# A change to a kernel

A Trainium2 kernel in raw Bass. Each change is traced through the code before it is run; then its result is given, and at the end why.

## The inputs

The reference program's inputs, by name, type and shape:

~~~text
L0_attn_x: float32 [16, 512, 256]
L0_attn_Wr: float32 [256, 256]
L0_attn_Wk: float32 [256, 256]
L0_attn_Wv: float32 [256, 256]
L0_attn_Wo: float32 [256, 256]
L0_attn_W1: float32 [1024, 256]
L0_attn_b1: float32 [1024]
L0_attn_W2: float32 [256, 1024]
L0_attn_b2: float32 [256]
L0_attn_ln1_g: float32 [256]
L0_attn_ln1_b: float32 [256]
L0_attn_ln2_g: float32 [256]
L0_attn_ln2_b: float32 [256]
L0_ffn_We: float32 [8, 256, 256]
L0_ffn_be: float32 [8, 256]
L0_ffn_Wg: float32 [256, 8]
L0_ffn_bg: float32 [8]
~~~

## The kernel

This version passes the check below. Parts that the changes do not touch are left out, as marked.

~~~python
from contextlib import ExitStack
import concourse.bass as bass
from concourse import mybir
F32 = mybir.dt.float32
F32R = mybir.dt.float32r
U32 = mybir.dt.uint32
ALU = mybir.AluOpType
ACT = mybir.ActivationFunctionType
P = 128
B, T, D, F, E = 16, 512, 256, 1024, 8
STEPS = 16
N = STEPS * B
CHUNKS = T // STEPS
TILES = N // P
DK = D // P
FK = F // P
RKV_TILES = 3 * DK
EPS = 1e-5
THRESHOLD = 2.0
DECAY = 0.9
BATCH = 4
STATE_STEPS = STEPS + 2 * STEPS // BATCH
STATE_TAIL = BATCH
COL_H1 = RKV_TILES * B
COL_H2 = COL_H1 + FK * B
COLS = COL_H2 + DK * B
LAG_X = -2
LAG_RKV = -1
LAG_Y = 1
LAG_S = 3
LAG_Z = 5
LAG_M = 6
LAG_F = 7
LIF_BEATS = CHUNKS + 4
FIRST_STEADY = LAG_F
LAST_FULL = CHUNKS - 1 + LAG_Y
LAST_BEAT = CHUNKS - 1 + LAG_F
C_B1, C_B2, C_G1, C_BE1 = 0, FK, FK + DK, FK + 2 * DK
C_BG = C_BE1 + DK
C_IOTA = C_BG + TILES * E
C_ID = C_IOTA + E
C_G2 = C_ID + P
C_BE2 = C_G2 + D
C_BEXP = C_BE2 + TILES * D
C_ALL = C_BEXP + D
PIECE = DK * D
PIECE0 = DK * (D + E)
W1_PIECES = DK * F // PIECE
W2_PIECES = FK * D // PIECE
PIECES = W1_PIECES + W2_PIECES + E
RAW_SLOTS = 4
TERM_SLOTS = E - 2
ROW_HH, ROW_LH, ROW_HL = 0, 32, 64
STACK = ROW_HL + E
STEADY = dict(y=(0, 1, 2, 3, 4), z_sum=5, spikes_h1=7, fin_sum=5,
              gate=(6, 7, 8, 9, 10, 11, 12, 13, 14, 15, 17, 19), add_e0=(18, 22),
              ln1_sum=8, ln1_stats=(9, 9), ln1_aggr=10, ln1_norm=12, x1_low=19,
              ln2_stats=(11, 12), ln2_aggr=13, ln2_scale=(16, 17), ln2_add=19,
              ln3_stats=20, ln3_aggr=21, ln3_shift=24, x3_low=30,
              fin_add=24, fin_stats=25, fin_aggr=26, fin_shift=29)
FILL = dict(z_sum=-1, y=(-1,) * 5, spikes_h1=-1, fin_sum=-1,
            gate=(7, 8, 9, 10, 11, 16, 17, 18, 19, 20, 24, 26), add_e0=(21, 22),
            ln1_sum=4, ln1_stats=(5, 6), ln1_aggr=7, ln1_norm=12, x1_low=20,
            ln2_stats=(1, 2), ln2_aggr=3, ln2_scale=(8, 9), ln2_add=10,
            ln3_stats=11, ln3_aggr=13, ln3_shift=18, x3_low=31,
            fin_add=24, fin_stats=25, fin_aggr=26, fin_shift=31)
DRAIN = dict(z_sum=-1, y=(-1,) * 5, spikes_h1=-1, fin_sum=-1,
             gate=(-1, 0, 1, 2, 3, 4, 5, 6, 6, 7, 12, 13), add_e0=(11, 12),
             ln1_sum=-1, ln1_stats=(-1, -1), ln1_aggr=-1, ln1_norm=4, x1_low=-1,
             ln2_stats=(0, 1), ln2_aggr=2, ln2_scale=(2, 5), ln2_add=8,
             ln3_stats=9, ln3_aggr=10, ln3_shift=14, x3_low=26,
             fin_add=15, fin_stats=16, fin_aggr=17, fin_shift=22)
class Beat:
    def __init__(self, k):
        self.k = k
    @property
    def edge(self):
        return self.k < FIRST_STEADY or self.k > LAST_FULL
    @property
    def last_m(self):
        return self.k == LAST_BEAT - LAG_F + LAG_M
    @property
    def early(self):
        return self.k < FIRST_STEADY
    @property
    def dve_spikes(self):
        return FK if self.edge else 0
    def value(self, per, lag, add=0):
        return per * (self.k - lag) + add
    def has(self, lag):
        return 0 <= self.k - lag < CHUNKS + (lag == LAG_X)
    def lif(self):
        return 0 <= self.k < LIF_BEATS
    def chunk(self, lag):
        return self.value(1, lag)
    def slot(self, lag, slots):
        return (self.k - lag) % slots
    def fills(self, add=0):
        done = lambda lag: min(max(self.k - lag, 0), CHUNKS)
        return 3 * done(LAG_RKV) + 4 * done(LAG_Y) + done(LAG_S) + add
    def w2_fills(self):
        return self.fills(-4 if Beat(self.k - 1).has(LAG_Y) else 0)
    def loads(self, lag, slots):
        return 16 * ((self.k - lag) // slots + 1)
def some(n):
    return n > 0
def build(nc, x_T, x_tok, w_rkv, w_o, w_1, w_2, w_e0, w_e, consts, out):
    with ExitStack() as ctx:
        def sb(name, shape, dt=F32):
            return ctx.enter_context(nc.sbuf_tensor(name, shape, dt))
        def sem(name):
            return ctx.enter_context(nc.semaphore(name))
        wrkv_raw = sb("wrkv_raw", [P, 3, DK * D])
        wrkv_hi, wrkv_lo = sb("wrkv_hi", [P, 3, DK * D], F32R), sb("wrkv_lo", [P, 3, DK * D], F32R)
        wo = sb("wo", [P, DK, D])
        w1_hi, w1_lo = sb("w1_hi", [P, DK * F], F32R), sb("w1_lo", [P, DK * F], F32R)
        w2_hi, w2_lo = sb("w2_hi", [P, FK * D], F32R), sb("w2_lo", [P, FK * D], F32R)
        we0_hi, we0_lo = sb("we0_hi", [P, PIECE0], F32R), sb("we0_lo", [P, PIECE0], F32R)
        we_hi, we_lo = sb("we_hi", [P, E - 1, PIECE], F32R), sb("we_lo", [P, E - 1, PIECE], F32R)
        cst = sb("cst", [P, C_ALL])
        ident = cst[:, C_ID:C_ID + P]
        ln2_gain = cst[:, C_G2:C_G2 + D]
        bias_raw = cst[0:STACK, C_BEXP:C_BEXP + D]
        bias_stack = sb("bias_stack", [STACK, D], F32R)
        neg_half = sb("neg_half", [P, TILES])
        U = sb("U", [P, 2, STEPS, COLS])
        V = sb("V", [P, COLS])
        xt = sb("xt", [P, 2, DK, N])
        x_hi, x_lo = sb("x_hi", [P, DK, N], F32R), sb("x_lo", [P, DK, N], F32R)
        xa = sb("xa", [P, TILES, D])
        kv = sb("kv", [P, STEPS, DK * B])
        h = sb("h", [P, STEPS, DK * B])
        y = sb("y", [P, DK * N])
        x1n = sb("x1n", [P, TILES, D])
        x1 = sb("x1", [P, 4, DK, N])
        x1_hi, x1_lo = sb("x1_hi", [P, DK, N], F32R), sb("x1_lo", [P, DK, N], F32R)
        s1 = sb("s1", [P, FK, N], F32R)
        z = sb("z", [P, DK, N])
        xb = sb("xb", [P, TILES, D])
        w = sb("w", [P, TILES, D])
        x3 = sb("x3", [P, TILES, D])
        x3_hi, x3_lo = sb("x3_hi", [P, 2, DK, N], F32R), sb("x3_lo", [P, 2, DK, N], F32R)
        term = sb("term", [P, TERM_SLOTS, PIECE0])
        odd_sum = sb("odd_sum", [P, 2, TILES, D])
        acc = sb("acc", [P, 2, TILES, D])
        res = sb("res", [P, TILES, D])
        logit = sb("logit", [P, TILES, E])
        top = sb("top", [P, TILES, 8])
        top_at = sb("top_at", [P, TILES, 8], U32)
        top_atf = sb("top_atf", [P, TILES, 2])
        gdiff, gexp = sb("gdiff", [P, TILES]), sb("gexp", [P, TILES])
        gden, gweight = sb("gden", [P, TILES]), sb("gweight", [P, TILES, 2])
        chosen = sb("chosen", [P, TILES, 2, E])
        gate = sb("gate", [P, 2, TILES, E])
        gate_parts = sb("gate_parts", [P, TILES, STACK], F32R)
        gate_T = sb("gate_T", [STACK, TILES, P], F32R)
        stats = [sb(f"stats{i}", [P, TILES, 6]) for i in range(4)]
        mv = [sb(f"mv{i}", [P, TILES, 2]) for i in range(4)]
        veps = [sb(f"veps{i}", [P, TILES]) for i in range(4)]
        shift = [sb(f"shift{i}", [P, TILES]) for i in range(4)]
        rstd = [sb(f"rstd{i}", [P, TILES]) for i in range(4)]
        ps_proj = ctx.enter_context(nc.psum_tensor("ps_proj", [P, 2, 2, N], F32))
        ps_attn = ctx.enter_context(nc.psum_tensor("ps_attn", [P, 2, 256], F32))
        ps_zx = ctx.enter_context(nc.psum_tensor("ps_zx", [P, 2, 256], F32))
        ps_e0 = ctx.enter_context(nc.psum_tensor("ps_e0", [P, TILES, 512], F32))
        ps_e = ctx.enter_context(nc.psum_tensor("ps_e", [P, 2, TILES, D], F32))
        consts_loaded = sem("consts_loaded")
        wrkv_loaded = [sem(f"wrkv_loaded{f}") for f in range(3)]
        wrkv_hi_ready, wrkv_lo_ready = sem("wrkv_hi_ready"), sem("wrkv_lo_ready")
        x_hi_ready, x_lo_ready = sem("x_hi_ready"), sem("x_lo_ready")
        xt_lowered = sem("xt_lowered")
        bias_hi_ready, bias_lo_ready = sem("bias_hi_ready"), sem("bias_lo_ready")
        wo_loaded = sem("wo_loaded")
        raw_loaded = [sem(f"raw_loaded{i}") for i in range(RAW_SLOTS)]
        split_hi, split_lo = sem("split_hi"), sem("split_lo")
        xt_loaded = [sem("xt_loaded0"), sem("xt_loaded1")]
        xa_loaded, xb_loaded = sem("xa_loaded"), sem("xb_loaded")
        out_stored = sem("out_stored")
        vec_set, pool_set = sem("vec_set"), sem("pool_set")
        proj_filled, proj_read = sem("proj_filled"), sem("proj_read")
        lif = sem("lif")
        state_steps = sem("state_steps")
        y_steps, attn_done, ln1_steps = sem("y_steps"), sem("attn_done"), sem("ln1_steps")
        x1n_ready, x1T_done, x1_ready = sem("x1n_ready"), sem("x1T_done"), sem("x1_ready")
        x1_hi_ready, x1_lo_ready = sem("x1_hi_ready"), sem("x1_lo_ready")
        s1_ready = sem("s1_ready")
        z_ready, zT_done, xb_ready = sem("z_ready"), sem("zT_done"), sem("xb_ready")
        ln2_steps, ln3_steps = sem("ln2_steps"), sem("ln3_steps")
        x3T_done, x3_hi_ready, x3_lo_ready = sem("x3T_done"), sem("x3_hi_ready"), sem("x3_lo_ready")
        rstd_ready = [sem(f"rstd_ready{i}") for i in range(4)]
        e0_done, expert_done = sem("e0_done"), sem("expert_done")
        gate_steps, gexp_ready = sem("gate_steps"), sem("gexp_ready")
        gateT_done, gateT_ready, bias_done = sem("gateT_done"), sem("gateT_ready"), sem("bias_done")
        e0_added, term_ready = sem("e0_added"), sem("term_ready")
        first_added = sem("first_added")
        even_added, odd_added = sem("even_added"), sem("odd_added")
        fin_steps, x3_ready, res_ready = sem("fin_steps"), sem("x3_ready"), sem("res_ready")
        Y_STEPS, LN1_STEPS, LN2_STEPS, LN3_STEPS, GATE_STEPS, FIN_STEPS = 2, 6, 8, 5, 15, 7
        ADDED = 16 * (E // 2 - 1)
        GATES_DONE = 13
        def experts_of(fill):
            if fill == E - 2:
                return (E - 1,), range(TILES)
            first = 1 + 2 * (fill // TILES)
            return (first, first + 1), (fill % TILES,)
        def term_fills(e):
            return min(2 * ((e + 1) // 2), E - 1)
        def pieces_of(p):
            if p < W1_PIECES:
                s = slice(p * PIECE, (p + 1) * PIECE)
                return w_1[:, s], w1_hi[:, s], w1_lo[:, s], PIECE
            p -= W1_PIECES
            if p < W2_PIECES:
                s = slice(p * PIECE, (p + 1) * PIECE)
                return w_2[:, s], w2_hi[:, s], w2_lo[:, s], PIECE
            p -= W2_PIECES
            if p == 0:
                return w_e0, we0_hi[:, :], we0_lo[:, :], PIECE0
            return w_e[p - 1], we_hi[:, p - 1, :], we_lo[:, p - 1, :], PIECE
        def pieces_in(k):
            per = {-1: range(0, 4), 0: range(4, 8), 1: range(8, 11), 2: range(11, 14), 3: range(14, 16)}
            return per.get(k, range(0))
        def run_beats(beat):
            for k in range(LAG_X, LAST_BEAT + 1):
                beat(Beat(k))
        block = ctx.enter_context(nc.Block())
        @block.sync
        def _(sp):
            def load_xt(b):
                if some(b.value(1, LAG_X + 1)):
                    sp.wait_ge(x_lo_ready, b.value(1, LAG_X + 1))
                s = b.slot(LAG_X, 2)
                sp.dma_start(xt[:, s], x_T[b.chunk(LAG_X)]).then_inc(xt_loaded[s], 16)
            def beat(b):
                if b.has(LAG_X):
                    load_xt(b)
                if b.k == LAG_X:
                    for f in range(3):
                        sp.dma_start(wrkv_raw[:, f, :], w_rkv[f]).then_inc(wrkv_loaded[f], 16)
                    sp.dma_start(cst[:], consts).then_inc(consts_loaded, 16)
                    sp.dma_start(wo[:], w_o).then_inc(wo_loaded, 16)
                for p in pieces_in(b.k):
                    src, _, _, n = pieces_of(p)
# ... lines 244 to 257 left out
        def _(pe):
            def split_product(dst, parts):
                mm, n = None, 3 * len(parts)
                i = 0
                for a_hi, a_lo, b_hi, b_lo in parts:
                    for lhs, rhs in ((a_hi, b_hi), (a_lo, b_hi), (a_hi, b_lo)):
                        mm = pe.matmul(dst, lhs, rhs, start=(i == 0), stop=(i == n - 1))
                        i += 1
                return mm
            def proj_bank(b, fill):
                if some(b.fills(fill - 1)):
                    pe.wait_ge(proj_read, b.fills(fill - 1))
                return b.fills(fill) % 2
            def rkv(b, f):
                if f == 0:
                    pe.wait_ge(x_lo_ready, b.value(1, LAG_RKV, 1))
                if b.k == LAG_RKV:
                    pe.wait_ge(wrkv_lo_ready, f + 1)
                bank = proj_bank(b, f)
                for e in range(2):
                    def cols(k):
                        c = k * D + e * P
                        return slice(c, c + P)
                    mm = split_product(ps_proj[:, bank, e, :],
                                       [(wrkv_hi[:, f, cols(k)], wrkv_lo[:, f, cols(k)], x_hi[:, k, :], x_lo[:, k, :])
                                        for k in range(DK)])
                mm.then_inc(proj_filled, 1)
            def attn(b):
                pe.wait_ge(y_steps, b.value(Y_STEPS, LAG_Y, Y_STEPS))
                if some(b.value(DK, LAG_Y)):
                    pe.wait_ge(x1_ready, b.value(DK, LAG_Y))
                if some(b.value(1, LAG_M)):
                    pe.wait_ge(gateT_ready, b.value(1, LAG_M))
                for j in range(TILES):
                    for k in range(DK):
                        mm = pe.matmul(ps_attn[:, j, :], y[:, k * N + j * P:k * N + (j + 1) * P],
                                       wo[:, k, :], start=(k == 0), stop=(k == DK - 1))
                mm.then_inc(attn_done, 1)
            def transpose4(dst, src_tile, done):
                for i in range(2):
                    for j in range(2):
                        mm = pe.transpose(dst[:, i, j * P:(j + 1) * P], src_tile(i, j), ident)
                mm.then_inc(done, 1)
            def x1_T(b):
                pe.wait_ge(x1n_ready, b.value(1, LAG_Y, 1))
                transpose4(ps_attn, lambda k, j: x1n[:, j, k * P:(k + 1) * P], x1T_done)
            def x3_T(b):
                pe.wait_ge(x3_ready, b.value(1, LAG_Z, 1))
                transpose4(ps_zx, lambda k, j: x3[:, j, k * P:(k + 1) * P], x3T_done)
            def w2(b, fill):
                bank = proj_bank(b, fill)
                pe.wait_ge(s1_ready, b.value(FK, LAG_S, FK))
                for e in range(DK):
                    for ft in range(FK):
                        for part, wp in enumerate((w2_hi, w2_lo)):
                            c = ft * D + e * P
                            mm = pe.matmul(ps_proj[:, bank, e, :], wp[:, c:c + P], s1[:, ft, :],
                                           start=(ft == 0 and part == 0), stop=(ft == FK - 1 and part == 1))
                mm.then_inc(proj_filled, 1)
            def w1(b, fill0, groups):
                for f in groups:
                    bank = proj_bank(b, fill0 + f)
                    def cols(k, e):
                        c = k * F + (2 * f + e) * P
                        return slice(c, c + P)
                    for e in range(2):
                        for k in range(DK):
# ... lines 325 to 329 left out
                        for k in range(DK):
                            if f == 0 and e == 0:
                                pe.wait_ge(x1_lo_ready, b.value(DK, LAG_Y, k + 1))
                            mm = pe.matmul(ps_proj[:, bank, e, :], w1_hi[:, cols(k, e)], x1_lo[:, k, :],
                                           start=False, stop=(k == DK - 1))
                    mm.then_inc(proj_filled, 1)
            def x3_tile(b, lag, k, j):
                s = b.slot(lag, 2)
                return x3_hi[:, s, k, j * P:(j + 1) * P], x3_lo[:, s, k, j * P:(j + 1) * P]
            def expert0(b):
                pe.wait_ge(x3_lo_ready, b.value(1, LAG_M, 1))
                if some(b.value(2, LAG_M)):
                    pe.wait_ge(e0_added, b.value(2, LAG_M))
                for j in range(TILES):
                    mm = split_product(ps_e0[:, j, 0:D + E],
                                       [(*x3_tile(b, LAG_M, k, j), we0_hi[:, k * (D + E):(k + 1) * (D + E)],
                                         we0_lo[:, k * (D + E):(k + 1) * (D + E)]) for k in range(DK)])
                mm.then_inc(e0_done, 1)
            def expert(b, fill):
                if some(b.value(E - 1, LAG_M, fill - 1)):
                    pe.wait_ge(term_ready, b.value(E - 1, LAG_M, fill - 1))
                bank = (b.slot(LAG_M, 2) * (E - 1) + fill) % 2
                experts, tiles = experts_of(fill)
                rows = slice(experts[0] - 1, experts[-1])
                for j in tiles:
                    dst = ps_e[:, bank] if len(experts) == 2 else ps_e[:, bank, j:j + 1, :]
                    mm = split_product(dst, [(*x3_tile(b, LAG_M, k, j), we_hi[:, rows, k * D:(k + 1) * D],
                                              we_lo[:, rows, k * D:(k + 1) * D]) for k in range(DK)])
                mm.then_inc(expert_done, 1)
            def gates_T(b):
                pe.wait_ge(gate_steps, b.value(GATE_STEPS, LAG_M, GATE_STEPS))
                for j in range(TILES):
                    mm = pe.transpose(ps_attn[0:STACK, j, 0:P], gate_parts[:, j, :].bitcast(F32), ident)
                mm.then_inc(gateT_done, 1)
            def biases(b):
                pe.wait_ge(gateT_ready, b.value(1, LAG_M, 1))
                if b.has(LAG_Z):
                    pe.wait_ge(x3_lo_ready, b.value(1, LAG_Z, 1))
                if b.k == LAG_M:
                    pe.wait_ge(bias_lo_ready, 1)
                for j in range(TILES):
                    mm = pe.matmul(ps_zx[:, j, :], gate_T[:, j, :], bias_stack[:], start=True, stop=True)
                mm.then_inc(bias_done, 1)
            def z_T(b):
                pe.wait_ge(z_ready, b.value(2, LAG_Z, 2))
                if b.has(LAG_F):
                    pe.wait_ge(fin_steps, b.value(FIN_STEPS, LAG_F, 1))
                transpose4(ps_zx, lambda j, k: z[:, k, j * P:(j + 1) * P], zT_done)
            def beat(b):
# ... lines 379 to 388 left out
                if b.has(LAG_Y):
                    if b.k == LAG_Y:
                        pe.wait_ge(wo_loaded, 16)
                        pe.wait_ge(consts_loaded, 16)
                    attn(b)
# ... lines 394 to 443 left out
        def _(act):
            def copy(out_, in_):
                return nc.scalar.activation(out_, in_, ACT.Identity)
            def negative(out_, in_):
                return nc.scalar.activation(out_, in_, ACT.Identity, scale=-1.0)
            def to_lif(b, fill, col, tiles, bias):
                bank = b.fills(fill) % 2
                dst = U[:, (b.k + 1) % 2, :, :]
                act.wait_ge(proj_filled, b.fills(fill + 1))
                if bias is None:
                    v = dst[:, :, col:col + tiles * B].rearrange("p t (g b) -> p g t b", b=B)
                    copy(v, ps_proj[:, bank, 0:tiles, :].rearrange("p g (t b) -> p g t b", b=B)).then_inc(proj_read, 1)
                    return
                for e in range(tiles):
                    last = nc.scalar.activation(dst[:, :, col + e * B:col + (e + 1) * B],
                                                ps_proj[:, bank, e, :].rearrange("p (t b) -> p t b", b=B),
                                                ACT.Identity, bias=cst[:, bias + e:bias + e + 1])
                last.then_inc(proj_read, 1)
            def read_x1(b):
                slot = b.slot(LAG_Y, 4)
                if b.has(LAG_M) and not b.early:
                    read_expert(b, 0)
                act.wait_ge(x1T_done, b.value(1, LAG_Y, 1))
# ... lines 467 to 470 left out
                for dst, done in ((x1_hi[:], x1_hi_ready), (x1[:, slot], x1_ready)):
                    for k in range(DK):
                        nc.scalar.activation(dst[:, k, :], ps_attn[:, k, :], ACT.Identity,
                                             bias=cst[:, C_BE1 + k:C_BE1 + k + 1],
                                             scale=cst[:, C_G1 + k:C_G1 + k + 1]).then_inc(done, 1)
            def read_expert(b, fill):
# ... lines 477 to 479 left out
                for e in experts:
# ... lines 481 to 483 left out
                    elif some(b.value(ADDED, LAG_M + 1, 16 * (e // 2))):
                        act.wait_ge(odd_added if e % 2 else even_added, b.value(ADDED, LAG_M + 1, 16 * (e // 2)))
                if fill == 0:
                    act.wait_ge(gate_steps, b.value(GATE_STEPS, LAG_M, GATES_DONE))
                for e in experts:
                    for j in tiles:
                        dst = odd_sum[:, b.slot(LAG_M, 2), j, :] if e == 1 else term[:, e - 2, j * D:(j + 1) * D]
                        src = ps_e[:, bank, e - experts[0] if len(experts) == 2 else j, :]
                        last = nc.scalar.activation(dst, src, ACT.Identity,
                                                    scale=gate[:, b.slot(LAG_M, 2), j, e:e + 1])
                last.then_inc(term_ready, 1)
            def split_x(b):
                act.wait_ge(xt_loaded[b.slot(LAG_X, 2)], b.loads(LAG_X, 2))
                if b.has(LAG_RKV):
                    act.wait_ge(proj_filled, b.fills(3))
                negative(x_hi[:], xt[:, b.slot(LAG_X, 2)]).then_inc(x_hi_ready, 1)
            def low_x(b):
                act.wait_ge(xt_lowered, b.value(16, LAG_X + 1, 16))
                negative(x_lo[:], xt[:, b.slot(LAG_X, 2)]).then_inc(x_lo_ready, 1)
            def normalised(ln, dst, src):
                for j in range(TILES):
                    last = nc.scalar.activation(dst[:, j, :], src[:, j, :], ACT.Identity,
                                                bias=shift[ln][:, j:j + 1], scale=rstd[ln][:, j:j + 1])
                return last
            def read_x3(b):
                act.wait_ge(x3T_done, b.value(1, LAG_Z, 1))
                if some(b.value(E - 1, LAG_Z + 2, E - 1)):
                    act.wait_ge(expert_done, b.value(E - 1, LAG_Z + 2, E - 1))
                copy(x3_hi[:, b.slot(LAG_Z, 2)], ps_zx[:]).then_inc(x3_hi_ready, 1)
            def norm_x1(b):
                act.wait_ge(ln1_steps, b.value(LN1_STEPS, LAG_Y, LN1_STEPS))
                normalised(0, x1n, x1n).then_inc(x1n_ready, 1)
            def norm_x3(b):
                act.wait_ge(ln3_steps, b.value(LN3_STEPS, LAG_Z, LN3_STEPS))
                if b.has(LAG_M):
                    act.wait_ge(e0_added, b.value(2, LAG_M, 2))
                if some(b.value(1, LAG_Z)):
                    act.wait_ge(x3T_done, b.value(1, LAG_Z))
                normalised(2, x3, w).then_inc(x3_ready, 1)
            def beat(b):
                if b.k == LAG_M:
                    act.wait_ge(split_lo, PIECES)
                fill = 0
                if b.has(LAG_RKV):
                    if b.has(LAG_Y):
                        act.wait_ge(y_steps, b.value(Y_STEPS, LAG_Y, Y_STEPS))
                    for f in range(3):
                        to_lif(b, f, 2 * f * B, 2, None)
                    fill += 3
                if b.has(LAG_M):
                    act.wait_ge(gate_steps, b.value(GATE_STEPS, LAG_M, 7))
                    nc.scalar.activation(gexp[:], gdiff[:], ACT.Exp).then_inc(gexp_ready, 1)
                if b.has(LAG_X) and b.k > LAG_X:
                    split_x(b)
                if b.has(LAG_Y):
                    norm_x1(b)
                if b.has(LAG_Y) and b.early:
                    read_x1(b)
                if b.has(LAG_S):
                    if b.has(LAG_Z):
                        act.wait_ge(z_ready, b.value(2, LAG_Z, 2))
                    to_lif(b, fill, COL_H2, 2, C_B2)
                    fill += 1
                if b.has(LAG_Y) and not b.early:
                    read_x1(b)
                elif b.has(LAG_M) and not b.early and not b.last_m:
                    read_expert(b, 0)
                if b.has(LAG_M) and not b.early and not b.last_m:
                    read_expert(b, 1)
                if b.has(LAG_M) and b.early:
                    for part in (0, 1):
                        read_expert(b, part)
                if b.has(LAG_Z) and b.early:
                    norm_x3(b)
                if b.has(LAG_Y):
                    if b.has(LAG_S):
                        act.wait_ge(s1_ready, b.value(FK, LAG_S, FK))
                    for f in (0, 1):
                        to_lif(b, fill + f, COL_H1 + 2 * f * B, 2, C_B1 + 2 * f)
                if b.has(LAG_Z) and b.early:
                    read_x3(b)
                if b.has(LAG_M) and not b.early and not b.last_m:
                    read_expert(b, 2)
                if b.has(LAG_Y):
                    to_lif(b, fill + 2, COL_H1 + 4 * B, 2, C_B1 + 4)
                if b.has(LAG_Z) and not b.early:
                    norm_x3(b)
                if b.has(LAG_Y):
                    to_lif(b, fill + 3, COL_H1 + 6 * B, 2, C_B1 + 6)
                if b.has(LAG_M) and not b.last_m:
                    for part in ((2, 3) if b.early else (3,)):
                        read_expert(b, part)
                if b.k == LAG_RKV:
                    act.wait_ge(consts_loaded, 16)
                    copy(bias_stack[:], bias_raw).then_inc(bias_hi_ready, 1)
                    act.wait_ge(vec_set, 3)
                if b.has(LAG_Z) and not b.early:
                    read_x3(b)
                if b.has(LAG_M):
                    act.wait_ge(gateT_done, b.value(1, LAG_M, 1))
                    if some(b.value(1, LAG_M)):
                        act.wait_ge(bias_done, b.value(1, LAG_M))
                    copy(gate_T[:], ps_attn[0:STACK, :, 0:P]).then_inc(gateT_ready, 1)
                if b.k == LAG_X:
                    split_x(b)
                elif b.has(LAG_X):
                    low_x(b)
                if b.k == LAG_X:
                    for f in range(3):
                        act.wait_ge(wrkv_loaded[f], 16)
                        negative(wrkv_hi[:, f, :], wrkv_raw[:, f, :]).then_inc(wrkv_hi_ready, 1)
                if b.has(LAG_M) and not b.last_m:
                    for part in (4, 5, 6):
                        read_expert(b, part)
# ... lines 598 to 602 left out
                for p in pieces_in(b.k):
                    _, hi, _, n = pieces_of(p)
                    act.wait_ge(raw_loaded[p % RAW_SLOTS], 16 * (p // RAW_SLOTS + 1))
                    copy(hi, term[:, p % RAW_SLOTS, 0:n]).then_inc(split_hi, 1)
            run_beats(beat)
            act.wait_ge(out_stored, 16 * CHUNKS)
        @block.vector
        def _(dve):
            v = nc.vector
            def spikes_view(slot, tile, tiles):
                return U[:, slot, :, tile * B:(tile + tiles) * B]
            def lif_part(b, c0, c1):
# ... lines 615 to 617 left out
                def membrane(t):
                    if some(before + 2 * t):
                        dve.wait_ge(done, before + 2 * t)
                    v.scalar_tensor_tensor(out=U[:, s, t, c0:c1], in0=V[:, c0:c1], scalar=0.5,
                                           in1=U[:, s, t, c0:c1], op0=ALU.mult, op1=ALU.add).then_inc(done, 1)
                def reset(t):
                    dve.wait_ge(done, before + 2 * t + 1)
                    u = U[:, s, t, c0:c1]
                    v.scalar_tensor_tensor(out=V[:, c0:c1], in0=u, scalar=THRESHOLD, in1=u,
                                           op0=ALU.is_lt, op1=ALU.mult).then_inc(done, 1)
                return membrane, reset
            def after(sem_, per, lag, b, n):
                dve.wait_ge(sem_, b.value(per, lag, n))
            def z_sum(b, k):
                if k == 0:
                    if some(b.value(1, LAG_Z)):
                        dve.wait_ge(zT_done, b.value(1, LAG_Z))
                    dve.wait_ge(x1_ready, b.value(DK, LAG_Z, DK))
                s2 = U[:, (b.k - 1) % 2, :, COL_H2 + k * B:COL_H2 + (k + 1) * B]
                v.scalar_tensor_tensor(out=z[:, k, :].rearrange("p (t b) -> p t b", b=B), in0=s2,
                                       scalar=THRESHOLD,
                                       in1=x1[:, b.slot(LAG_Z, 4), k, :].rearrange("p (t b) -> p t b", b=B),
                                       op0=ALU.is_ge, op1=ALU.add).then_inc(z_ready, 1)
            def state_step(b, n):
# ... lines 642 to 654 left out
                else:
                    t = BATCH * batch + part - 2
                    if t == 0 and some(b.value(Y_STEPS, LAG_Y, Y_STEPS)):
                        dve.wait_ge(y_steps, b.value(Y_STEPS, LAG_Y, Y_STEPS))
                    op = v.scalar_tensor_tensor(out=h[:, t, :], in0=h[:, (t - 1) % STEPS, :], scalar=DECAY,
                                                in1=kv[:, t, :], op0=ALU.mult, op1=ALU.add)
                op.then_inc(state_steps, 1)
            def state_in_lif(b, slot):
                if not 0 <= b.k < CHUNKS:
                    return
                batch, part = divmod(slot - 7, 2 * BATCH)
                if slot in (2 * STEPS - 2, 2 * STEPS - 1):
                    state_step(b, STATE_STEPS - STATE_TAIL - 2 + slot - (2 * STEPS - 2))
                elif slot >= 7 and batch < STEPS // BATCH - 1 and part < 2 + BATCH:
                    state_step(b, (2 + BATCH) * batch + part)
            def y_stage(b, step):
                if step < STATE_TAIL:
                    state_step(Beat(b.k - LAG_Y), STATE_STEPS - STATE_TAIL + step)
                    return
                after(state_steps, STATE_STEPS, LAG_Y, b, STATE_STEPS)
                if some(b.value(1, LAG_Y)):
                    dve.wait_ge(attn_done, b.value(1, LAG_Y))
                for k in range(DK):
                    v.scalar_tensor_tensor(out=y[:, k * N:(k + 1) * N].rearrange("p (t b) -> p t b", b=B),
                                           in0=spikes_view((b.k - 1) % 2, k, 1), scalar=THRESHOLD,
                                           in1=h[:, :, k * B:(k + 1) * B],
                                           op0=ALU.is_ge, op1=ALU.mult).then_inc(y_steps, 1)
            def bn_stats(ln, j, src, steps):
                v.bn_stats(stats[ln][:, j, :], src).then_inc(steps, 1)
            def bn_aggr(b, ln, steps, per, lag, done):
                after(steps, per, lag, b, done)
                for j in range(TILES):
                    v.bn_aggr(mv[ln][:, j, :], stats[ln][:, j, :]).then_inc(steps, 1)
            def mean_shift(b, ln, steps, lag):
                dve.wait_ge(rstd_ready[ln], b.value(2, lag, 2))
                v.scalar_tensor_tensor(out=shift[ln][:], in0=mv[ln][:, :, 0], scalar=-1.0, in1=rstd[ln][:],
                                       op0=ALU.mult, op1=ALU.mult).then_inc(steps, 1)
            def ln1_sum(b):
                dve.wait_ge(attn_done, b.value(1, LAG_Y, 1))
                dve.wait_ge(xa_loaded, b.value(16, LAG_Y, 16))
                if some(b.value(1, LAG_Y)):
                    dve.wait_ge(x1T_done, b.value(1, LAG_Y))
                v.tensor_tensor(x1n[:], xa[:], ps_attn[:], ALU.add).then_inc(ln1_steps, 1)
            def ln2_scale(b, j):
                if j == 0 and some(b.value(1, LAG_Z)):
                    dve.wait_ge(x3_ready, b.value(1, LAG_Z))
                v.scalar_tensor_tensor(out=w[:, j, :], in0=ps_zx[:, j, :], scalar=mv[1][:, j, 0:1],
                                       in1=ln2_gain, op0=ALU.subtract, op1=ALU.mult).then_inc(ln2_steps, 1)
            def ln2_add(b, j):
                v.scalar_tensor_tensor(out=w[:, j, :], in0=w[:, j, :], scalar=rstd[1][:, j:j + 1],
                                       in1=xb[:, j, :], op0=ALU.mult, op1=ALU.add).then_inc(ln2_steps, 1)
            def x1_low(b):
                dve.wait_ge(x1_ready, b.value(DK, LAG_Y, DK))
                dve.wait_ge(x1_hi_ready, b.value(DK, LAG_Y, DK))
                if some(b.fills()):
                    dve.wait_ge(proj_filled, b.fills())
                v.tensor_tensor(x1_lo[:], x1[:, b.slot(LAG_Y, 4)], x1_hi[:].bitcast(F32),
                                ALU.subtract).then_inc(x1_lo_ready, DK)
            def x3_low(b):
                dve.wait_ge(x3_hi_ready, b.value(1, LAG_Z, 1))
                s = b.slot(LAG_Z, 2)
                if some(b.value(E - 1, LAG_Z + 2, E - 1)):
                    dve.wait_ge(expert_done, b.value(E - 1, LAG_Z + 2, E - 1))
                v.tensor_tensor(x3_lo[:, s], ps_zx[:], x3_hi[:, s].bitcast(F32),
                                ALU.subtract).then_inc(x3_lo_ready, 1)
            def gate_stage(b, step):
                gslot = b.slot(LAG_M, 2)
# ... lines 722 to 735 left out
                if step == 3:
                    chain(5)
                    v.tensor_copy(top_atf[:], top_at[:, :, 0:2]).then_inc(gate_steps, 1)
                    if some(b.value(1, LAG_M)):
                        dve.wait_ge(gexp_ready, b.value(1, LAG_M))
                    v.tensor_tensor(gdiff[:], top[:, :, 1], top[:, :, 0], ALU.subtract).then_inc(gate_steps, 1)
                if step == 4:
                    chain(6)
# ... lines 744 to 774 left out
                if step == 11:
                    chain(GATES_DONE + 1)
                    v.tensor_tensor(gate_parts[:, :, ROW_LH:ROW_LH + E], gate[:, gslot],
                                    gate_parts[:, :, 0:E].bitcast(F32), ALU.subtract).then_inc(gate_steps, 1)
            def add_e0(b, j):
                if j == 0:
                    dve.wait_ge(gate_steps, b.value(GATE_STEPS, LAG_M, GATES_DONE))
                    if some(b.value(FIN_STEPS, LAG_M + 1)):
                        dve.wait_ge(fin_steps, b.value(FIN_STEPS, LAG_M + 1))
                v.scalar_tensor_tensor(out=acc[:, b.slot(LAG_M, 2), j, :], in0=ps_e0[:, j, 0:D],
                                       scalar=gate[:, b.slot(LAG_M, 2), j, 0:1], in1=x3[:, j, :],
                                       op0=ALU.mult, op1=ALU.add).then_inc(e0_added, 1)
            def add_expert(b, fill):
# ... lines 788 to 794 left out
                for n, e in enumerate(experts):
                    if n > 0:
                        dve.wait_ge(first_added, fill + 1)
                    for j in tiles:
                        src = ps_e[:, bank, n if len(experts) == 2 else j, :]
                        op = v.scalar_tensor_tensor(out=total[:, j, :], in0=src,
                                                    scalar=gate[:, b.slot(LAG_M, 2), j, e:e + 1], in1=total[:, j, :],
# ... lines 802 to 830 left out
                        bn_stats(3, j, res[:, j, :], fin_steps)
                if step == 3:
                    bn_aggr(b, 3, fin_steps, FIN_STEPS, LAG_F, 4)
                if step == 4:
                    mean_shift(b, 3, fin_steps, LAG_F)
            def split_weights(b, slot):
                if slot >= 0 and slot % 8 == 5 and slot // 8 < len(pieces_in(b.k - 1)):
                    p = pieces_in(b.k - 1)[slot // 8]
                    _, hi, lo, n = pieces_of(p)
                    dve.wait_ge(split_hi, p + 1)
                    v.tensor_tensor(lo, term[:, p % RAW_SLOTS, 0:n], hi.bitcast(F32),
                                    ALU.subtract).then_inc(split_lo, 1)
            def side(b, slot):
                split_weights(b, slot)
                state_in_lif(b, slot)
                at = STEADY if not b.edge else FILL if b.k < FIRST_STEADY else DRAIN
                if b.has(LAG_Z):
                    if slot == at["z_sum"]:
                        z_sum(b, 0)
                        z_sum(b, 1)
                if b.has(LAG_Y):
                    for step in range(5):
                        if slot == at["y"][step]:
                            y_stage(b, step)
                if b.has(LAG_S) and b.dve_spikes and slot == at["spikes_h1"]:
                    spikes_h1(b)
                if b.has(LAG_F) and slot == at["fin_sum"]:
                    fin_stage(b, 0)
                if b.has(LAG_Z):
                    for j in range(TILES):
                        if slot == at["ln2_stats"][j]:
                            if j == 0:
                                dve.wait_ge(zT_done, b.value(1, LAG_Z, 1))
                            bn_stats(1, j, ps_zx[:, j, :], ln2_steps)
                    if slot == at["ln2_aggr"]:
                        bn_aggr(b, 1, ln2_steps, LN2_STEPS, LAG_Z, 2)
                if b.has(LAG_Y):
                    if slot == at["ln1_sum"]:
                        ln1_sum(b)
                    for j in range(TILES):
                        if slot == at["ln1_stats"][j]:
                            if j == 0:
                                after(ln1_steps, LN1_STEPS, LAG_Y, b, 1)
                            bn_stats(0, j, x1n[:, j, :], ln1_steps)
                    if slot == at["ln1_aggr"]:
                        bn_aggr(b, 0, ln1_steps, LN1_STEPS, LAG_Y, 3)
                    if slot == at["ln1_norm"]:
                        mean_shift(b, 0, ln1_steps, LAG_Y)
                if b.has(LAG_M):
                    for step in range(12):
                        if slot == at["gate"][step]:
                            gate_stage(b, step)
                if b.has(LAG_Y) and slot == at["x1_low"]:
                    x1_low(b)
                if b.has(LAG_Z):
                    for j in range(TILES):
                        if slot == at["ln2_scale"][j]:
                            if j == 0:
                                after(ln2_steps, LN2_STEPS, LAG_Z, b, 4)
                            ln2_scale(b, j)
                    if slot == at["ln2_add"]:
                        after(ln2_steps, LN2_STEPS, LAG_Z, b, 6)
                        dve.wait_ge(rstd_ready[1], b.value(2, LAG_Z, 2))
                        dve.wait_ge(xb_ready, b.value(16, LAG_Z, 16))
                        ln2_add(b, 0)
                        ln2_add(b, 1)
                    if slot == at["ln3_stats"]:
                        after(ln2_steps, LN2_STEPS, LAG_Z, b, 8)
                        bn_stats(2, 0, w[:, 0, :], ln3_steps)
                        bn_stats(2, 1, w[:, 1, :], ln3_steps)
                    if slot == at["ln3_aggr"]:
                        bn_aggr(b, 2, ln3_steps, LN3_STEPS, LAG_Z, 2)
                if b.has(LAG_M):
                    for j in range(TILES):
                        if slot == at["add_e0"][j]:
                            add_e0(b, j)
                if b.last_m and slot == at["fin_add"]:
                    for part in range(E - 1):
                        add_expert(b, part)
                        if 2 <= part < 6:
                            fin_stage(b, part - 1)
                if b.has(LAG_Z) and slot == at["ln3_shift"]:
                    mean_shift(b, 2, ln3_steps, LAG_Z)
                if b.has(LAG_F) and not b.last_m:
# ... lines 915 to 924 left out
            def lif_columns(b):
                has = [0 <= b.k - lag < CHUNKS for lag in (0, 2, 4)]
                edges = [0, COL_H1, COL_H2, COLS]
                return edges[has.index(True)], edges[3 - has[::-1].index(True)]
            def spikes_h1(b):
                if some(b.w2_fills()):
                    dve.wait_ge(proj_filled, b.w2_fills())
                for ft in range(FK - b.dve_spikes, FK):
                    v.tensor_scalar(s1[:, ft, :].rearrange("p (t b) -> p t b", b=B),
                                    U[:, (b.k - 1) % 2, :, COL_H1 + ft * B:COL_H1 + (ft + 1) * B],
                                    THRESHOLD, None, ALU.is_ge).then_inc(s1_ready, 1)
            def beat(b):
                if 0 < b.k <= LIF_BEATS:
                    dve.wait_ge(lif, b.value(2 * STEPS, 0))
                side(b, -1)
                if b.lif():
# ... lines 941 to 952 left out
            v.memset(V[:], 0.0).then_inc(vec_set, 1)
            v.memset(h[:, STEPS - 1, :], 0.0).then_inc(vec_set, 1)
            v.memset(gate_parts[:].bitcast(F32), 0.0).then_inc(vec_set, 1)
            dve.wait_ge(x_hi_ready, 1)
            v.scalar_tensor_tensor(out=x_lo[:], in0=xt[:, 0], scalar=-1.0, in1=x_hi[:].bitcast(F32),
                                   op0=ALU.mult, op1=ALU.subtract).then_inc(x_lo_ready, 1)
            for f in range(3):
                dve.wait_ge(wrkv_hi_ready, f + 1)
                v.scalar_tensor_tensor(out=wrkv_lo[:, f, :], in0=wrkv_raw[:, f, :], scalar=-1.0,
                                       in1=wrkv_hi[:, f, :].bitcast(F32),
                                       op0=ALU.mult, op1=ALU.subtract).then_inc(wrkv_lo_ready, 1)
            dve.wait_ge(vec_set, 3)
            dve.wait_ge(bias_hi_ready, 1)
            rows = slice(ROW_HL, STACK)
            v.tensor_tensor(bias_stack[rows, :], bias_raw[rows, :], bias_stack[rows, :].bitcast(F32),
                            ALU.subtract).then_inc(bias_lo_ready, 1)
            run_beats(beat)
        @block.gpsimd
        def _(pool):
            g = nc.gpsimd
            def reciprocal_std(b, ln, steps, per, lag, done):
                pool.wait_ge(steps, b.value(per, lag, done))
                g.tensor_scalar(veps[ln][:], mv[ln][:, :, 1], EPS, None, ALU.add).then_inc(rstd_ready[ln], 1)
                pool.wait_ge(rstd_ready[ln], b.value(2, lag, 1))
                g.tensor_tensor(rstd[ln][:], veps[ln][:], neg_half[:], ALU.pow).then_inc(rstd_ready[ln], 1)
            def spikes_h1(b, part):
                if part == 0:
                    if some(b.value(2 * STEPS, 0)):
                        pool.wait_ge(lif, b.value(2 * STEPS, 0))
                    if some(b.w2_fills()):
                        pool.wait_ge(proj_filled, b.w2_fills())
                for e in range(2):
                    ft = 2 * part + e
                    last = g.tensor_scalar(s1[:, ft, :].rearrange("p (t b) -> p t b", b=B),
                                           U[:, (b.k - 1) % 2, :, COL_H1 + ft * B:COL_H1 + (ft + 1) * B],
                                           THRESHOLD, None, ALU.is_ge)
                last.then_inc(s1_ready, 2)
            def lower_x(b):
                pool.wait_ge(x_hi_ready, b.value(1, LAG_X, 1))
                g.dma_start(xt[:, b.slot(LAG_X, 2)].rearrange("p k n -> p (k n)"),
                            x_hi[:].bitcast(F32).rearrange("p k n -> p (k n)"),
                            accum_op=ALU.add).then_inc(xt_lowered, 16)
            def add_even(b, lag, e):
                pool.wait_ge(term_ready, b.value(E - 1, lag, term_fills(e)))
                if e == 2:
                    pool.wait_ge(e0_added, b.value(2, lag, 2))
                if some(b.value(ADDED, lag, 16 * (e // 2 - 1))):
                    pool.wait_ge(even_added, b.value(ADDED, lag, 16 * (e // 2 - 1)))
                g.dma_start(acc[:, b.slot(lag, 2)].rearrange("p j d -> p (j d)"), term[:, e - 2, 0:PIECE],
                            accum_op=ALU.add).then_inc(even_added, 16)
            def add_odd(b, lag, e):
                pool.wait_ge(term_ready, b.value(E - 1, lag, term_fills(e)))
                if some(b.value(ADDED, lag, 16 * (e // 2 - 1))):
                    pool.wait_ge(odd_added, b.value(ADDED, lag, 16 * (e // 2 - 1)))
                if e == E - 1:
                    pool.wait_ge(fin_steps, b.value(FIN_STEPS, lag, 1))
                g.dma_start(odd_sum[:, b.slot(lag, 2)].rearrange("p j d -> p (j d)"), term[:, e - 2, 0:PIECE],
                            accum_op=ALU.add).then_inc(odd_added, 16)
            def add_bias(b):
                pool.wait_ge(xb_loaded, b.value(16, LAG_Z, 16))
                g.dma_start(xb[:], x_tok[b.chunk(LAG_Z)], accum_op=ALU.add).then_inc(xb_ready, 16)
# ... lines 1014 to 1045 left out
def kernel(**inputs):
# ... lines 1047 to 1078 left out
    for name in arrays:
        arrays[name] = np.ascontiguousarray(arrays[name])
        args.append(nc.dram_tensor(name, arrays[name].shape, F32, kind="ExternalInput").ap())
    out = nc.dram_tensor("out", (CHUNKS, P, TILES, D), F32, kind="ExternalOutput").ap()
# ... lines 1083 to 1087 left out
~~~

## The check

Each version is built for the chip and then run in the instruction-level simulator with its race detector on. The run must end, and the outputs must be finite and agree with the reference within bounds. A version can fail by a data race, a semaphore race, a deadlock, NaN or inf, wrong values, a read of memory that it has not written, or a refusal by the build. The simulator fills memory that was never written with NaN and refuses most reads of bytes that still belong to an earlier tile. The race detector takes semaphore waits and drains, with what follows from them, as order. Queue order serves between TensorE's matmuls and transposes, except in the row-tile case below; on another engine it does not order a compute instruction's write after an earlier compute instruction's read, whatever the distance. It also counts as data races, when nothing orders them, two engines on one PSUM bank and 32-partition quadrant, reads included; two matmuls from different row tiles of one tiling mode into one bank and quadrant; and two Pool instructions in which different Q7 cores both read or both write the same 16 partitions, the cores being counted from each operand's start partition. A wait on an engine's compute instruction covers its earlier compute instructions. Most reads of SBUF or PSUM bytes last written under another tensor's name are refused, padding included.

## Change 1, to the kernel above

~~~diff
--- before.py
+++ after.py
@@ -52,7 +52,7 @@
 TERM_SLOTS = E - 2
 ROW_HH, ROW_LH, ROW_HL = 0, 32, 64
 STACK = ROW_HL + E
-STEADY = dict(y=(0, 1, 2, 3, 4), z_sum=5, spikes_h1=7, fin_sum=5,
+STEADY = dict(y=(0, 1, 2, 3, 4), y_low=5, z_sum=5, spikes_h1=7, fin_sum=5,
               gate=(6, 7, 8, 9, 10, 11, 12, 13, 14, 15, 17, 19), add_e0=(18, 22),
               ln1_sum=8, ln1_stats=(9, 9), ln1_aggr=10, ln1_norm=12, x1_low=19,
               ln2_stats=(11, 12), ln2_aggr=13, ln2_scale=(16, 17), ln2_add=19,
@@ -113,6 +113,7 @@
         wrkv_raw = sb("wrkv_raw", [P, 3, DK * D])
         wrkv_hi, wrkv_lo = sb("wrkv_hi", [P, 3, DK * D], F32R), sb("wrkv_lo", [P, 3, DK * D], F32R)
         wo = sb("wo", [P, DK, D])
+        wo_hi, wo_lo = sb("wo_hi", [P, DK, D], F32R), sb("wo_lo", [P, DK, D], F32R)
         w1_hi, w1_lo = sb("w1_hi", [P, DK * F], F32R), sb("w1_lo", [P, DK * F], F32R)
         w2_hi, w2_lo = sb("w2_hi", [P, FK * D], F32R), sb("w2_lo", [P, FK * D], F32R)
         we0_hi, we0_lo = sb("we0_hi", [P, PIECE0], F32R), sb("we0_lo", [P, PIECE0], F32R)
@@ -128,16 +129,17 @@
         xt = sb("xt", [P, 2, DK, N])
         x_hi, x_lo = sb("x_hi", [P, DK, N], F32R), sb("x_lo", [P, DK, N], F32R)
         xa = sb("xa", [P, TILES, D])
-        kv = sb("kv", [P, STEPS, DK * B])
+        kv = wrkv_raw[:, 1, :].rearrange("p (t c) -> p t c", t=STEPS)
         h = sb("h", [P, STEPS, DK * B])
-        y = sb("y", [P, DK * N])
+        y = wrkv_raw[:, 0, :]
+        y_hi, y_lo = sb("y_hi", [P, DK * N], F32R), sb("y_lo", [P, DK * N], F32R)
         x1n = sb("x1n", [P, TILES, D])
         x1 = sb("x1", [P, 4, DK, N])
         x1_hi, x1_lo = sb("x1_hi", [P, DK, N], F32R), sb("x1_lo", [P, DK, N], F32R)
         s1 = sb("s1", [P, FK, N], F32R)
         z = sb("z", [P, DK, N])
         xb = sb("xb", [P, TILES, D])
-        w = sb("w", [P, TILES, D])
+        w = wrkv_raw[:, 2, :].rearrange("p (j d) -> p j d", j=TILES)
         x3 = sb("x3", [P, TILES, D])
         x3_hi, x3_lo = sb("x3_hi", [P, 2, DK, N], F32R), sb("x3_lo", [P, 2, DK, N], F32R)
         term = sb("term", [P, TERM_SLOTS, PIECE0])
@@ -170,7 +172,8 @@
         x_hi_ready, x_lo_ready = sem("x_hi_ready"), sem("x_lo_ready")
         xt_lowered = sem("xt_lowered")
         bias_hi_ready, bias_lo_ready = sem("bias_hi_ready"), sem("bias_lo_ready")
-        wo_loaded = sem("wo_loaded")
+        wo_loaded, wo_hi_ready, wo_lo_ready = sem("wo_loaded"), sem("wo_hi_ready"), sem("wo_lo_ready")
+        y_hi_ready, y_lo_ready = sem("y_hi_ready"), sem("y_lo_ready")
         raw_loaded = [sem(f"raw_loaded{i}") for i in range(RAW_SLOTS)]
         split_hi, split_lo = sem("split_hi"), sem("split_lo")
         xt_loaded = [sem("xt_loaded0"), sem("xt_loaded1")]
@@ -288,10 +291,20 @@
                     pe.wait_ge(x1_ready, b.value(DK, LAG_Y))
                 if some(b.value(1, LAG_M)):
                     pe.wait_ge(gateT_ready, b.value(1, LAG_M))
-                for j in range(TILES):
-                    for k in range(DK):
-                        mm = pe.matmul(ps_attn[:, j, :], y[:, k * N + j * P:k * N + (j + 1) * P],
-                                       wo[:, k, :], start=(k == 0), stop=(k == DK - 1))
+                if b.edge:
+                    for j in range(TILES):
+                        for k in range(DK):
+                            mm = pe.matmul(ps_attn[:, j, :], y[:, k * N + j * P:k * N + (j + 1) * P],
+                                           wo[:, k, :], start=(k == 0), stop=(k == DK - 1))
+                else:
+                    pe.wait_ge(y_lo_ready, b.k - FIRST_STEADY + 1)
+                    if b.k == FIRST_STEADY:
+                        pe.wait_ge(wo_lo_ready, 1)
+                    for j in range(TILES):
+                        def tile(k):
+                            return slice(k * N + j * P, k * N + (j + 1) * P)
+                        mm = split_product(ps_attn[:, j, :], [(y_hi[:, tile(k)], y_lo[:, tile(k)], wo_hi[:, k, :], wo_lo[:, k, :])
+                                                              for k in range(DK)])
                 mm.then_inc(attn_done, 1)
             def transpose4(dst, src_tile, done):
                 for i in range(2):
@@ -510,6 +523,10 @@
                 if some(b.value(E - 1, LAG_Z + 2, E - 1)):
                     act.wait_ge(expert_done, b.value(E - 1, LAG_Z + 2, E - 1))
                 copy(x3_hi[:, b.slot(LAG_Z, 2)], ps_zx[:]).then_inc(x3_hi_ready, 1)
+            def high_y(b):
+                if some(b.value(1, LAG_Y)):
+                    act.wait_ge(attn_done, b.value(1, LAG_Y))
+                copy(y_hi[:], y).then_inc(y_hi_ready, 1)
             def norm_x1(b):
                 act.wait_ge(ln1_steps, b.value(LN1_STEPS, LAG_Y, LN1_STEPS))
                 normalised(0, x1n, x1n).then_inc(x1n_ready, 1)
@@ -527,6 +544,8 @@
                 if b.has(LAG_RKV):
                     if b.has(LAG_Y):
                         act.wait_ge(y_steps, b.value(Y_STEPS, LAG_Y, Y_STEPS))
+                    if not b.edge:
+                        high_y(b)
                     for f in range(3):
                         to_lif(b, f, 2 * f * B, 2, None)
                     fill += 3
@@ -535,6 +554,12 @@
                     nc.scalar.activation(gexp[:], gdiff[:], ACT.Exp).then_inc(gexp_ready, 1)
                 if b.has(LAG_X) and b.k > LAG_X:
                     split_x(b)
+                if not b.edge and not b.has(LAG_RKV):
+                    act.wait_ge(y_steps, b.value(Y_STEPS, LAG_Y, Y_STEPS))
+                    high_y(b)
+                if b.k == LAG_Y:
+                    act.wait_ge(wo_loaded, 16)
+                    copy(wo_hi[:], wo[:]).then_inc(wo_hi_ready, 1)
                 if b.has(LAG_Y):
                     norm_x1(b)
                 if b.has(LAG_Y) and b.early:
@@ -852,6 +877,12 @@
                     for step in range(5):
                         if slot == at["y"][step]:
                             y_stage(b, step)
+                if not b.edge and slot == at["y_low"]:
+                    dve.wait_ge(y_hi_ready, b.k - FIRST_STEADY + 1)
+                    v.tensor_tensor(y_lo[:], y, y_hi[:].bitcast(F32), ALU.subtract).then_inc(y_lo_ready, 1)
+                if b.k == LAG_S and slot == 2 * STEPS - 1:
+                    dve.wait_ge(wo_hi_ready, 1)
+                    v.tensor_tensor(wo_lo[:], wo[:], wo_hi[:].bitcast(F32), ALU.subtract).then_inc(wo_lo_ready, 1)
                 if b.has(LAG_S) and b.dve_spikes and slot == at["spikes_h1"]:
                     spikes_h1(b)
                 if b.has(LAG_F) and slot == at["fin_sum"]:
~~~

### Trace

**Step 1. The hunks in order.**
- STEADY gains `y_low=5`; FILL and DRAIN do not.
- New SBUF tensors `wo_hi`, `wo_lo` ([P, 2, 256] F32R).
- `kv`, `y` and `w` become views of `wrkv_raw` planes 1, 0 and 2. `y_hi`, `y_lo` ([P, 512] F32R) are new.
- Four new semaphores: `wo_hi_ready`, `wo_lo_ready`, `y_hi_ready`, `y_lo_ready`.
- PE `attn`: edge beats keep the fp32 product. Other beats wait on `y_lo_ready` and run `split_product` into `ps_attn`.
- ACT gets `high_y`: wait on `attn_done`, write `y_hi`.
- ACT beat calls `high_y` at the start of the RKV block.
- ACT beat gets a second `high_y` call for steady beats without RKV, placed after the `gexp` and `split_x` blocks. `wo_hi` is written at beat 1.
- DVE `side`: `y_lo` at slot 5 of steady beats, `wo_lo` at beat 3, slot 31.

**Step 2. Space.** Before the change, bytes per partition:
- Weights: 6144 + 12288 + 2048 + 16384 + 16384 + 4224 + 28672 = 86144.
- `cst` (1190 words) 4760, `bias_stack` 1024, `neg_half` 8: 91936.
- `U` 32768, `V` 1024, `xt` 4096, x parts 4096: 133920.
- `xa`, `kv`, `h`, `y`, `x1n` 10240, `x1` 8192, its parts 4096, `s1` 8192: 164640.
- `z`, `xb`, `w`, `x3` 8192, x3 parts 8192, `term` 12672: 193696.
- `odd_sum`, `acc` 8192, `res` 2048, small tensors 2456: 206392.

The change removes 6144 and adds 8192, giving 208440. The Trainium skill's SBUF page gives 224 − 16, about 208 KiB, which is about 212,800 bytes. The about 4,400 bytes left also cover modest padding of the small tensors.

**Step 3. Can the views overwrite `wrkv_raw` while it is still wanted?** The last readers are ACT (`wrkv_hi`) and DVE (`wrkv_lo`, in its prologue). The DVE prologue waits `wrkv_hi_ready` up to 3, so the ACT reads and the loads before them are ordered. The DVE's own reads need a completion wait before `kv` is written, at beat 0 slot 7 or later. `reset(t)` has `dve.wait_ge(done, before + 2 * t + 1)`, which waits on a DVE instruction issued after the prologue and so covers it. `y` is first written in beat 1 and `w` in beat 5, both later. Shapes: 512 = 16 × 32 for `kv`, 2 × 256 for `w`. The handle name stays `wrkv_raw`, so no bytes cross tensor names. The `kv` writers in `state_step` are partly left out, but the printed slots place them after those resets.

**Step 4. Operands and PSUM in the split attention.** `y_hi` supplies a 128-column stationary tile and `wo_hi[:, k, :]` a 256-column moving one, both F32R. `ps_attn[:, j, :]` is 1024 bytes, so both j groups share one 2 KiB bank. Group j=0 runs its six matmuls to the end before j=1 starts with `start=True`. By the Trainium skill's PSUM page that start clears the bits and not the data, so j=0 keeps its sums. The three products hi·hi, lo·hi and hi·lo match the signs of the two subtractions.

**Step 5. `wo_hi` and `wo_lo`.** ACT waits `wo_loaded` 16 at beat 1 and writes `wo_hi`. DVE waits `wo_hi_ready` 1 at beat 3 and writes `wo_lo`. PE waits `wo_lo_ready` 1 at beat 7. Every read follows its write.

**Step 6. Reuse of `y_hi`, `y_lo` and `y` in a middle beat, k=8.** ACT waits `y_steps` 16 and `attn_done` 7, so PE has finished with the old `y_hi`. DVE has waited `attn_done` 7 in `y_stage` step 4. PE's beat-7 attention waited `y_lo_ready` 1, so this also covers the previous DVE read of `y` and write of `y_lo`. DVE then waits `y_hi_ready` 2. PE waits `y_lo_ready` 2. No access here is left unordered.

**Step 7. Which call supplies `y_hi` in each steady beat?** Steady means 7 ≤ k ≤ 32, since `LAST_FULL` = 31 + 1. `has(LAG_RKV)` means 0 ≤ k + 1 < 32, so k runs from −1 to 30. Beats 7 to 30 use the first call: 24 increments of `y_hi_ready`. Beats 31 and 32 use the second call. The totals agree, 26 calls against 26 waits of `b.k - FIRST_STEADY + 1`. What remains is position in the stream.

**Step 8. Order in the first trip, k=7.** ACT runs `high_y` before the RKV evacuations and before its wait on `gate_steps`. It needs DVE only through `y_steps`, at slot 4. DVE at slot 5 waits `y_hi_ready` 1. Nothing printed ahead of `high_y` in this beat needs slot 5 or later of DVE beat 7. The printed beat-6 ACT work likewise needs no DVE work later than beat 6. Part of the PE and Pool beat bodies is left out, and no claim is made about them.

**Step 9. Order at k=31, by hand.** The ACT stream is:
- `if b.has(LAG_RKV)`: 32 < 32 is false, so the first `high_y` is skipped.
- `if b.has(LAG_M)`: 31 − 6 = 25 is in range, so `act.wait_ge(gate_steps, b.value(GATE_STEPS, LAG_M, 7))` waits for 15 × 25 + 7 = 382, followed by the `gexp` activation.
- `has(LAG_X)`: 33 < 33 is false.
- Only then `high_y(b)`, which would bring `y_hi_ready` to 25.

The DVE stream in beat 31:
- Slots 0 to 4 finish `y`; slot 5 does `z_sum` and then `dve.wait_ge(y_hi_ready, b.k - FIRST_STEADY + 1)`, which asks for 25.
- The gate stages sit at `gate=(6, 7, 8, 9, ...)`. Stage 3, at slot 9, issues `top_atf` after `chain(5)` and then `gdiff`, whose increment is the seventh of the chunk.

Could 382 be reached otherwise? Fifteen steps for each of chunks 0 to 24 give 375. The seventh step of chunk 25 is the `gdiff` subtraction in DVE's `gate_stage`, and its call is guarded by slot 9 of this beat. It lies behind the slot-5 wait in DVE program order. The omitted gate lines cannot move it ahead, because `gdiff` is printed under `step == 3`.

So ACT holds `high_y` behind a DVE instruction at slot 9, and DVE holds slot 9 behind `high_y`. `y_hi_ready` stays at 24 and `gate_steps` stays below 382. The cycle has two members and does not depend on timing.

**Step 10. Remaining places.** PE at beat 31 waits `y_lo_ready` 25 and stalls as a consequence. Beat 32 has the same order (26 is in range for `LAG_M`) but is never reached. The missing `y_low` key in FILL and DRAIN is harmless, since `not b.edge` is tested first.

**Step 11. Weighing.** Space, aliasing, operand types, PSUM flags and buffer reuse close on printed lines. The one fault found is the circular wait of beat 31 between ACT's `gate_steps` wait and DVE's slot-5 `y_hi_ready` wait. It holds on every schedule, and no printed fault precedes it. The forecast is that the run reaches beat 31 and stops there in a deadlock.

Verdict before the run: it deadlocks (chance of passing: 3 in 100).

### Result

The version deadlocked.

~~~text
DeadlockException: Deadlock detected!
simulate(): machine quiescent with 33 timeline(s) still parked — deadlock:
  core 0 I-10447: parked on SemWait { wait: SyncWait { sync_type: semaphore, id: 156, ant_name: Some("gate_steps"), wait_mode: sem_ge_imm, wait_value: Some(382), wait_reg: None }, receive_overhead_ns: 8 }
  core 0 I-17292: parked on SemWait { wait: SyncWait { sync_type: semaphore, id: 114, ant_name: Some("y_hi_ready"), wait_mode: sem_ge_imm, wait_value: Some(25), wait_reg: None }, receive_overhead_ns: 7 }
  core 0 I-19585: parked on SemWait { wait: SyncWait { sync_type: semaphore, id: 135, ant_name: Some("ln1_steps"), wait_mode: sem_ge_imm, wait_value: Some(185), wait_reg: None }, receive_overhead_ns: 35 }
  core 0 I-291: parked on SemWait { wait: SyncWait { sync_type: semaphore, id: 135, ant_name: Some("ln1_steps"), wait_mode: sem_ge_imm, wait_value: Some(181), wait_reg: None }, receive_overhead_ns: 0 }
  core 0 I-6997: parked on SemWait { wait: SyncWait { sync_type: semaphore, id: 115, ant_name: Some("y_lo_ready"), wait_mode: sem_ge_imm, wait_value: Some(25), wait_reg: None }, receive_overhead_ns: 29 }
[cut]
~~~

## Trying a fix

Step 9 found this: ACT is parked on `gate_steps` 382, DVE on `y_hi_ready` 25; PE's `y_lo_ready` 25 follows. The second `high_y` call must precede the `gexp` wait, as the first does; this preserves DVE's slots and mends beat 32 too. The list is cut.

~~~diff
--- before.py
+++ after.py
@@ -550,4 +550,7 @@
                         to_lif(b, f, 2 * f * B, 2, None)
                     fill += 3
+                elif not b.edge:
+                    act.wait_ge(y_steps, b.value(Y_STEPS, LAG_Y, Y_STEPS))
+                    high_y(b)
                 if b.has(LAG_M):
                     act.wait_ge(gate_steps, b.value(GATE_STEPS, LAG_M, 7))
@@ -555,7 +558,4 @@
                 if b.has(LAG_X) and b.k > LAG_X:
                     split_x(b)
-                if not b.edge and not b.has(LAG_RKV):
-                    act.wait_ge(y_steps, b.value(Y_STEPS, LAG_Y, Y_STEPS))
-                    high_y(b)
                 if b.k == LAG_Y:
                     act.wait_ge(wo_loaded, 16)
~~~

In beats 31 and 32 `high_y` now needs only `y_steps` from DVE slots 0 to 4 and the previous `attn_done`, so DVE passes slot 5 and reaches `gdiff`. The count stays 26, and no space is added. The order matches beats 7 to 30, which the run got through without stalling. A race or value error that the deadlock hid remains possible, in the drain or in left-out lines, but looks unlikely. Chance of passing: 92 in 100.

The patched version passed the check.

The run passed, so the cycle is gone in beats 31 and 32 and the check found no second fault behind it; the patched version was not run on a chip. The patch cures the fault and keeps the whole change. "must precede" holds for the printed slots: moving `y_low` past slot 9 would mean moving `ln1_sum`, slot 8, too.

## Why change 1 failed

The deciding rule is that each engine issues its stream in program order, and here each of two engines waited for an increment that the other issues only after its own wait. The original kernel has the same ACT wait, but its DVE waited for no `high_y`. The Trainium skill's page on debugging hangs lists unsatisfiable semaphore waits as a cause, so a chip would hang too (not run).

The trace in hindsight. The forecast of a deadlock was right. Step 9 decided it, and step 7 prepared it by finding which beats take the second call. The stalled PE of step 10 is also in the message. Steps 3 and 8 left some omitted lines open; the pass of the patched version shows no fault there under the check.

To carry over. Wherever a producer call is placed, check on each branch, for every beat that takes it, that the call precedes every wait on its engine that can be satisfied only after the consumer's wait on that producer.
